# Score matmuls read masked Q and K in place with 32-row contractions, and the stacking DMAs are removed

A Trainium2 kernel in raw Bass, reviewed for correctness before it was run.

## The reference

~~~python
import numpy as np
import jax
import jax.numpy as jnp
def _softmax(x, axis=-1):
    return jax.nn.softmax(x, axis=axis)
def _gelu(x):
    return jax.nn.gelu(x, approximate=True)
def _silu(x):
    return jax.nn.silu(x)
def _sigmoid(x):
    return jax.nn.sigmoid(x)
def _layernorm(x, axis=-1, eps=1e-05):
    m = jnp.mean(x, axis=axis, keepdims=True)
    v = jnp.var(x, axis=axis, keepdims=True)
    return (x - m) / jnp.sqrt(v + eps)
def _scatter_add(tgt, idx, src, axis=0):
    return tgt.at[idx].add(src)
def _segment_sum(src, seg, n):
    return jax.ops.segment_sum(src, seg, n)
kernel_name = 'mk_xattn_ffn_d1_seqx_r8_d8fa98'
def setup_inputs(seed: int=0):
    np.random.seed(seed)
    _w = jnp.asarray
    def _rec_inputs():
        import jax
        import jax.numpy as jnp
        _rk = jax.random.key(seed)
        x = 7.22e-05 + 1 * jax.random.normal(jax.random.fold_in(_rk, 1), (32, 64, 512), jnp.float32)
        _lenS = 64 - jax.random.randint(jax.random.fold_in(_rk, 7), (32,), 0, max(1, 64 // 4) + 1, jnp.int32)
        _lenS2 = 64 - jax.random.randint(jax.random.fold_in(_rk, 8), (32,), 0, max(1, 64 // 4) + 1, jnp.int32)
        _ctx_4096P = jax.random.normal(jax.random.fold_in(_rk, 11), (32, 16, 512), jnp.float32)
        _ctx_4096c = jax.random.dirichlet(jax.random.fold_in(_rk, 511), 0.3 * jnp.ones((16,), jnp.float32), (32, 64))
        _ctx_4096t = jnp.einsum('bsk,bkd->bsd', _ctx_4096c, _ctx_4096P)
        _ctx_4096t = _ctx_4096t * jax.lax.rsqrt(jnp.mean(jnp.square(_ctx_4096t)) + 1e-12) * 0.953939
        ctx_4096 = 4.13588e-05 + 0.999923 * (_ctx_4096t + 0.3 * jax.random.normal(jax.random.fold_in(_rk, 611), (32, 64, 512), jnp.float32))
        return (x, ctx_4096)
    x, ctx_4096 = _rec_inputs()
    def _L0_xattn_setup():
        import jax, jax.numpy as jnp
        import numpy as np
        import math
        D_MODEL = 128
        NHEAD = 16
        MAX_SUP = 4
        DK = D_MODEL // NHEAD
        DM = D_MODEL * MAX_SUP
        B, S = (2, 128)
        key = jax.random.key(seed)
        ks = jax.random.split(key, 12)
        std = 0.02
        inp = {'q': jax.random.normal(ks[0], (B, S, DM), jnp.float32), 'k': jax.random.normal(ks[1], (B, S, DM), jnp.float32), 'v': jax.random.normal(ks[2], (B, S, DM), jnp.float32), 'Wq': jax.random.normal(ks[3], (DM, DM), jnp.float32) * std, 'bq': jnp.zeros((DM,), jnp.float32), 'Wk': jax.random.normal(ks[4], (DM, DM), jnp.float32) * std, 'bk': jnp.zeros((DM,), jnp.float32), 'Wv': jax.random.normal(ks[5], (DM, DM), jnp.float32) * std, 'bv': jnp.zeros((DM,), jnp.float32), 'interference': jax.random.normal(ks[6], (NHEAD, MAX_SUP, MAX_SUP), jnp.float32), 'amp': jnp.ones((1,), jnp.float32), 'Wo': jax.random.normal(ks[7], (DM, DM), jnp.float32) * std, 'bo': jnp.zeros((DM,), jnp.float32)}
        return inp
    _L0_xattn_all = _L0_xattn_setup()
    _L0_xattn_in = {k: v for k, v in _L0_xattn_all.items() if k in ('Wq', 'bq', 'Wk', 'bk', 'Wv', 'bv', 'interference', 'amp', 'Wo', 'bo')}
    del _L0_xattn_all
    def _L0_ffn_setup():
        import jax, jax.numpy as jnp
        import numpy as np
        HIDDEN = 512
        INTER = 1376
        GROUP = 128
        B, S = (4, 256)
        NIB = jnp.uint32(15)
        def _pack_rows(nib):
            r = nib.reshape(-1, 8, nib.shape[-1])
            shifts = (jnp.arange(8, dtype=jnp.uint32) * 4)[None, :, None]
            return jnp.sum(r << shifts, axis=1, dtype=jnp.uint32)
        def _pack_cols(nib):
            r = nib.reshape(nib.shape[0], -1, 8)
            shifts = (jnp.arange(8, dtype=jnp.uint32) * 4)[None, None, :]
            return jnp.sum(r << shifts, axis=2, dtype=jnp.uint32)
        def _dequant(qw, qz, sc, g_idx):
            shifts = jnp.arange(8, dtype=jnp.uint32) * 4
            wq = qw[:, None, :] >> shifts[None, :, None] & NIB
            wq = wq.reshape(-1, qw.shape[1]).astype(jnp.float32)
            zq = qz[:, :, None] >> shifts[None, None, :] & NIB
            zq = zq.reshape(qz.shape[0], -1).astype(jnp.float32) + 1.0
            return sc[g_idx] * (wq - zq[g_idx])
        key = jax.random.key(seed)
        ks = jax.random.split(key, 7)
        n_groups = HIDDEN // GROUP
        n_groups_d = INTER // GROUP
        x = jax.random.normal(ks[0], (B, S, HIDDEN), jnp.float32)
        nib_w_gu = jax.random.randint(ks[1], (HIDDEN, 2 * INTER), 0, 16).astype(jnp.uint32)
        nib_z_gu = jax.random.randint(ks[2], (n_groups, 2 * INTER), 0, 15).astype(jnp.uint32)
        qweight_gu = _pack_rows(nib_w_gu)
        qzeros_gu = _pack_cols(nib_z_gu)
        scales_gu = jax.random.uniform(ks[3], (n_groups, 2 * INTER), jnp.float32, 0.005, 0.02)
        g_idx_gu = jnp.arange(HIDDEN, dtype=jnp.int32) // GROUP
        nib_w_d = jax.random.randint(ks[4], (INTER, HIDDEN), 0, 16).astype(jnp.uint32)
        nib_z_d = jax.random.randint(ks[5], (n_groups_d, HIDDEN), 0, 15).astype(jnp.uint32)
        qweight_down = _pack_rows(nib_w_d)
        qzeros_down = _pack_cols(nib_z_d)
        scales_down = jax.random.uniform(ks[6], (n_groups_d, HIDDEN), jnp.float32, 0.005, 0.02)
        g_idx_down = jnp.arange(INTER, dtype=jnp.int32) // GROUP
        return {'x': x, 'qweight_gu': qweight_gu, 'qzeros_gu': qzeros_gu, 'scales_gu': scales_gu, 'g_idx_gu': g_idx_gu, 'qweight_down': qweight_down, 'qzeros_down': qzeros_down, 'scales_down': scales_down, 'g_idx_down': g_idx_down}
    _L0_ffn_all = _L0_ffn_setup()
    _L0_ffn_in = {k: v for k, v in _L0_ffn_all.items() if k in ('qweight_gu', 'qzeros_gu', 'scales_gu', 'g_idx_gu', 'qweight_down', 'qzeros_down', 'scales_down', 'g_idx_down')}
    del _L0_ffn_all
    return {'x': x, 'ctx_4096': ctx_4096, 'L0_xattn_Wq': _L0_xattn_in['Wq'], 'L0_xattn_bq': _L0_xattn_in['bq'], 'L0_xattn_Wk': _L0_xattn_in['Wk'], 'L0_xattn_bk': _L0_xattn_in['bk'], 'L0_xattn_Wv': _L0_xattn_in['Wv'], 'L0_xattn_bv': _L0_xattn_in['bv'], 'L0_xattn_interference': _L0_xattn_in['interference'], 'L0_xattn_amp': _L0_xattn_in['amp'], 'L0_xattn_Wo': _L0_xattn_in['Wo'], 'L0_xattn_bo': _L0_xattn_in['bo'], 'L0_ffn_qweight_gu': _L0_ffn_in['qweight_gu'], 'L0_ffn_qzeros_gu': _L0_ffn_in['qzeros_gu'], 'L0_ffn_scales_gu': _L0_ffn_in['scales_gu'], 'L0_ffn_g_idx_gu': _L0_ffn_in['g_idx_gu'], 'L0_ffn_qweight_down': _L0_ffn_in['qweight_down'], 'L0_ffn_qzeros_down': _L0_ffn_in['qzeros_down'], 'L0_ffn_scales_down': _L0_ffn_in['scales_down'], 'L0_ffn_g_idx_down': _L0_ffn_in['g_idx_down']}
def reference(x, ctx_4096, L0_xattn_Wq, L0_xattn_bq, L0_xattn_Wk, L0_xattn_bk, L0_xattn_Wv, L0_xattn_bv, L0_xattn_interference, L0_xattn_amp, L0_xattn_Wo, L0_xattn_bo, L0_ffn_qweight_gu, L0_ffn_qzeros_gu, L0_ffn_scales_gu, L0_ffn_g_idx_gu, L0_ffn_qweight_down, L0_ffn_qzeros_down, L0_ffn_scales_down, L0_ffn_g_idx_down):
    import jax
    import jax.numpy as jnp
    def _L0_xattn_ref(q, k, v, Wq, bq, Wk, bk, Wv, bv, interference, amp, Wo, bo):
        import jax, jax.numpy as jnp
        import numpy as np
        import math
        D_MODEL = 128
        NHEAD = 16
        MAX_SUP = 4
        DK = D_MODEL // NHEAD
        DM = D_MODEL * MAX_SUP
        B, S = (2, 128)
        b, s, dm = q.shape
        H, M = (interference.shape[0], interference.shape[1])
        dk = dm // (H * M)
        def proj(x, W, bias):
            y = x @ W.T + bias
            y = y.reshape(b, s, H, dk, M)
            return jnp.transpose(y, (0, 2, 1, 3, 4))
        qh = proj(q, Wq, bq)
        kh = proj(k, Wk, bk)
        vh = proj(v, Wv, bv)
        def interfere(x):
            return x + 0.1 * amp[0] * jnp.einsum('bhsdi,hij->bhsdj', x, interference)
        qh, kh, vh = (interfere(qh), interfere(kh), interfere(vh))
        scores = jnp.einsum('bhqdm,bhkdm->bhqkm', qh, kh) / math.sqrt(dk)
        weights = jax.nn.softmax(scores, axis=3)
        out = jnp.einsum('bhqkm,bhkdm->bhqdm', weights, vh)
        out = jnp.transpose(out, (0, 2, 1, 3, 4)).reshape(b, s, dm)
        return out @ Wo.T + bo
    def _L0_ffn_ref(x, qweight_gu, qzeros_gu, scales_gu, g_idx_gu, qweight_down, qzeros_down, scales_down, g_idx_down):
        import jax, jax.numpy as jnp
        import numpy as np
        HIDDEN = 512
        INTER = 1376
        GROUP = 128
        B, S = (4, 256)
        NIB = jnp.uint32(15)
        def _pack_rows(nib):
            r = nib.reshape(-1, 8, nib.shape[-1])
            shifts = (jnp.arange(8, dtype=jnp.uint32) * 4)[None, :, None]
            return jnp.sum(r << shifts, axis=1, dtype=jnp.uint32)
        def _pack_cols(nib):
            r = nib.reshape(nib.shape[0], -1, 8)
            shifts = (jnp.arange(8, dtype=jnp.uint32) * 4)[None, None, :]
            return jnp.sum(r << shifts, axis=2, dtype=jnp.uint32)
        def _dequant(qw, qz, sc, g_idx):
            shifts = jnp.arange(8, dtype=jnp.uint32) * 4
            wq = qw[:, None, :] >> shifts[None, :, None] & NIB
            wq = wq.reshape(-1, qw.shape[1]).astype(jnp.float32)
            zq = qz[:, :, None] >> shifts[None, None, :] & NIB
            zq = zq.reshape(qz.shape[0], -1).astype(jnp.float32) + 1.0
            return sc[g_idx] * (wq - zq[g_idx])
        w_gu = _dequant(qweight_gu, qzeros_gu, scales_gu, g_idx_gu)
        inter = jnp.einsum('bsh,hf->bsf', x, w_gu)
        gate, up = (inter[..., :INTER], inter[..., INTER:])
        h = jax.nn.silu(gate) * up
        w_d = _dequant(qweight_down, qzeros_down, scales_down, g_idx_down)
        return jnp.einsum('bsf,fh->bsh', h, w_d)
    x = x + _L0_xattn_ref(_layernorm(x, axis=-1), ctx_4096, ctx_4096, L0_xattn_Wq, L0_xattn_bq, L0_xattn_Wk, L0_xattn_bk, L0_xattn_Wv, L0_xattn_bv, L0_xattn_interference, L0_xattn_amp, L0_xattn_Wo, L0_xattn_bo)
    x = x + _L0_ffn_ref(_layernorm(x, axis=-1), L0_ffn_qweight_gu, L0_ffn_qzeros_gu, L0_ffn_scales_gu, L0_ffn_g_idx_gu, L0_ffn_qweight_down, L0_ffn_qzeros_down, L0_ffn_scales_down, L0_ffn_g_idx_down)
    return x
_drawn_inputs = setup_inputs
def setup_inputs(seed=0):
    import zlib
    import numpy as np
    out = dict(_drawn_inputs(seed))
    spreads = {'L0_xattn_bq': (0.0, 0.8),
     'L0_xattn_bk': (0.0, 0.8),
     'L0_xattn_bv': (0.0, 0.1),
     'L0_xattn_bo': (0.0, 0.1)}
    factors = {'L0_xattn_Wq': 4.326, 'L0_xattn_Wk': 4.162}
    for name, (base, spread) in spreads.items():
        noise = np.random.default_rng([zlib.crc32(name.encode()), seed]).standard_normal(out[name].shape)
        drawn = base * np.exp(spread * noise) if base else spread * noise
        out[name] = jnp.asarray(drawn.astype(out[name].dtype))
    for name, factor in factors.items():
        out[name] = (out[name] * factor).astype(out[name].dtype)
    return out
~~~

## The kernel before

This version passed the check below.

Parts that the change does not touch are left out, as marked.

~~~python
from contextlib import ExitStack
import concourse.bass as bass
from concourse import mybir
P = 128
F32 = mybir.dt.float32
F16 = mybir.dt.float16
I32 = mybir.dt.int32
U32 = mybir.dt.uint32
ALU = mybir.AluOpType
ACT = mybir.ActivationFunctionType
AX_X = mybir.AxisListType.X
ABSMAX = bass.bass_isa.ReduceOp.absmax
BATCH, SEQ, DM = 32, 64, 512
HEADS, SUP, DK = 16, 4, 8
INTER, GROUPS_GU, GROUPS_D = 1376, 4, 10
EPS = 1e-5
KB = DM // P
TOK = 256
TILES = TOK // P
NCHUNK = BATCH * SEQ // TOK
NB = TOK // SEQ
SLOTS = NB * HEADS // 4
FB = (INTER + P - 1) // P
UNITS = (FB + 1) // 2
VROW = 2 * 2 * DK + 1
LN_SCALE = 64.0
P_SCALE = 4096.0
TOP = 14
PASSES = ((0, 0), (0, 1), (1, 0))
OT_STEP = 10
T_ORDER = (["x2T0", "x2T1", "xT0", "xT1"] + [f"pT{s}" for s in range(OT_STEP)] + ["oT0"]
           + [f"pT{s}" for s in range(OT_STEP, SLOTS)] + ["oT1", "cT0", "cT1"])
T_USES = len(T_ORDER)
STEPS = SLOTS + 2
SLICES = 2 * STEPS
def width(block):
    return min(P, INTER - P * block)
def reached(engine, semaphore, value):
    if isinstance(value, int) and value <= 0:
        return
    engine.wait_ge(semaphore, value)
def build(nc, x, ctx_in, Wq, bq, Wk, bk, Wv, bv, interference, amp, Wo, bo,
          qw_gu, qz_gu, sc_gu, gi_gu, qw_d, qz_d, sc_d, gi_d, out):
    with ExitStack() as stack:
        def sb(name, shape, dt):
            return stack.enter_context(nc.sbuf_tensor(name, shape, dt))
        def sem(name):
            return stack.enter_context(nc.semaphore(name))
        WT = sb("WT", [P, 4, 2, KB, DM], F16)
        WGU = sb("WGU", [P, 2, KB, 2 * INTER], F16)
        WD = sb("WD", [P, 2, FB, DM], F16)
# ... lines 52 to 59 left out
        vareps = sb("vareps", [P, 4], F32)
        rstd = sb("rstd", [P, 4], F32)
        negmax = sb("negmax", [P, 2, 8], F32)
        osum = sb("osum", [P, 2, 8, DK], F32)
        rinv = sb("rinv", [P, 2, 8], F32)
        arena_bytes = 105 * 1024
        arena = sb("arena", [P, arena_bytes // 4], F32)
        at = [0]
        def carve(nbytes, dt, start=None):
            a = at[0] if start is None else start
            if start is None:
                at[0] += nbytes
            assert a % 4 == 0 and nbytes % 4 == 0 and a + nbytes <= arena_bytes, (a, nbytes)
            v = arena[:, a // 4:(a + nbytes) // 4]
            return v if dt == F32 else v.bitcast(dt)
        qstack = carve(16384, F16).rearrange("p (h n) -> p h n", h=HEADS)
        kstack = carve(16384, F16).rearrange("p (h n) -> p h n", h=HEADS)
        xin = carve(4096, F32).rearrange("p (t n) -> p t n", t=TILES)
        cin = carve(4096, F32).rearrange("p (t n) -> p t n", t=TILES)
        x2 = carve(4096, F32).rearrange("p (t n) -> p t n", t=TILES)
        xln = carve(4096, F32).rearrange("p (t n) -> p t n", t=TILES)
        actT = carve(4096, F16).rearrange("p (s k t) -> p s k t", s=2, k=KB)
        x2T = carve(4096, F16).rearrange("p (s k t) -> p s k t", s=2, k=KB)
        masked = carve(8192, F16).rearrange("p (r s n v t) -> p r s n v t", r=2, s=2, n=8, v=2)
        vsb = carve(2 * 2 * HEADS * VROW * 2, F16).rearrange("p (r q h n) -> p r q h n", r=2, q=2, h=HEADS)
        vv_words = carve(NB * 2 * HEADS * VROW * 2, F32)
        vv = vv_words.bitcast(F16).rearrange("p (b q h n) -> p b q h n", b=NB, q=2, h=HEADS)
        pring = carve(4096, F32).rearrange("p (r n) -> p r n", r=2)
        phl = carve(4096, F16).rearrange("p (r s n) -> p r s n", r=2, s=2)
        obuf = carve(2048, F32).rearrange("p (r n) -> p r n", r=2)
        hbuf = carve(4096, F32).rearrange("p (r n) -> p r n", r=2)
        hT = carve(FB * TOK * 2 * 2, F16).rearrange("p (s f t) -> p s f t", s=2, f=FB)
        wraw = carve(32768, F32, 0).rearrange("p (w g n) -> p w g n", w=4, g=KB)
        qw_bytes = FB * DM * 4
        qw_st = [carve(qw_bytes, U32, 32768 + i * qw_bytes) for i in range(2)]
        so = 32768 + 2 * qw_bytes
        tmat = carve(2048, F32, so).rearrange("p (g n) -> p g n", g=KB)
        maskm = carve(512, F32, so + 2048)
        iv = carve(64, F32, so + 2560)
# ... lines 99 to 114 left out
        bank = [stack.enter_context(nc.psum_tensor(f"bank{i}", [P, 512], F32)) for i in range(8)]
        SB, TB, JB, GB, UB = bank[0:2], bank[2:4], bank[4:6], bank[6], bank[7]
        MX = small[:, 0:10]
        MR = small[:, 10:20]
        BD = small[:, 20:31]
        PW = small[:, 31:42]
        SC = small[:, 42:53]
        IV = small[:, 53:64]
        KQ, KK, KV, KSM, KWO, KTANH, KH, KY = (small[:, 64 + i:65 + i] for i in range(8))
        T1, T2, T3, T4 = (small[:, 72 + i:73 + i] for i in range(4))
        MASK = small[:, 76:80]
        AMP = small[:, 80:81]
        GID = small[:, 81:82]
        NHALF = small[:, 82:83]
        BQR = small[:, 84:92]
        MXC = small[:, 92:92 + NCHUNK]
        bvx = zd
        S = {n: sem(n) for n in (
            "w_loaded", "wo_permuted", "const_loaded", "ctxm_loaded0", "ctxm_loaded1", "sc_loaded", "qwg_loaded", "qwu_loaded", "qwd_loaded", "gi_loaded",
            "pool_const", "pool_iv", "dve_setup", "t_ready", "fold_done", "fold_evicted", "bias_done", "bias_evicted",
            "max_ready", "max_all", "scale_ready", "whi_done", "wlo_done", "cmax_done",
            "sczu_done", "d_int", "d_sub", "d_w", "d_hi", "d_lo", "prep_done", "zero_done",
            "x_loaded", "ctx_loaded", "k_stacked", "q_stacked", "v_stacked", "y_stored0", "y_stored1",
            "tr_done", "proj_done", "s_done", "pv_done", "wo_done", "g_done", "u_done", "d_done",
            "t_hi", "qk_evicted", "v_hi", "exp_done", "tanh_done", "h_hi",
            "t_lo", "m_hi", "qm_ready", "v_evicted", "v_lo", "max_done", "sub_done", "o_step", "o_ready",
            "x2_part", "x2_ready", "ln_step", "ln_var", "xln_ready", "x2ln_ready", "g_freed", "h_ready", "y_ready",
            "ln_rstd", "h_lo")}
        tile_rows = lambda a: a.rearrange("b s n -> (b s) n").rearrange("(c t p) n -> c p t n", p=P, t=TILES)
        x_d, c_d, y_d = tile_rows(x), tile_rows(ctx_in), tile_rows(out)
        def ap(base, part, nparts, off, dims):
            a = base[part:part + nparts]
            return bass.AP(a.tensor, a.offset + off, [list(a.ap[0])] + [list(d) for d in dims])
        def t_at(c, name):
            if name.startswith("cT") and isinstance(c, int) and c < 0:
                return int(name[2:]) + 1
            if isinstance(c, int) and c == NCHUNK:
                return t_at(c - 1, f"cT{name[-1]}")
            return c * T_USES + T_ORDER.index(name) + 1
        def stack_dmas(e, c, which):
            dst, parts, name, base = ((kstack, (0, 0, 1, 1), "k_stacked", 0) if which == "k" else
                                      (qstack, (0, 1, 0, 1), "q_stacked", 2))
            for G in range(2):
                e.wait_ge(S["qm_ready"], 4 * c + base + G + 1)
                for r, part in enumerate(parts):
                    for a in range(4):
                        e.dma_start(ap(dst, 32 * r, 32, (8 * G + a) * 512, [(4 * 512, 2), (1, 512)]),
                                    ap(masked[:, G], 32 * a, 32, part * 1024, [(512, 2), (1, 512)])
                                    ).then_inc(S[name], 16)
        def v_dmas(e, c):
            for t in range(TILES):
                e.wait_ge(S["v_lo"], 2 * c + t + 1)
                for bb in range(2):
                    for q in range(2):
                        e.dma_start(vv[64 * q:64 * q + 64, 2 * t + bb, q, :, :],
                                    vsb[64 * bb:64 * bb + 64, t, q, :, :]).then_inc(S["v_stacked"], 16)
        def sync_chunk(e, c, first=False, last=False):
            reached(e, S["s_done"], SLOTS * c)
            stack_dmas(e, c, "k")
            reached(e, S["pv_done"], SLOTS * c)
            v_dmas(e, c)
            if not last:
                e.wait_ge(S["tr_done"], t_at(c - 1, "cT1"))
                e.dma_start(cin, c_d[c + 1]).then_inc(S["ctx_loaded"], 16)
            stack_dmas(e, c, "q")
            if not first:
                store(e, c - 1)
            if not last:
                e.wait_ge(S["x2_ready"], 2 * c + 2)
                e.dma_start(xin, x_d[c + 1]).then_inc(S["x_loaded"], 16)
        def store(e, f):
            for t in range(TILES):
                e.wait_ge(S["y_ready"], 2 * f + t + 1)
                e.dma_start(y_d[f, :, t, :], x2[:, t, :]).then_inc(S[f"y_stored{t}"], 16)
        def sync_setup(e):
            for w, a in enumerate((Wq, Wk, Wv, Wo)):
                e.dma_start(wraw[:, w], a.rearrange("(g p) n -> p g n", p=P)).then_inc(S["w_loaded"], 16)
            for g in range(KB):
                for a in range(4):
                    h = 4 * g + a
# ... lines 195 to 198 left out
            for i, b in enumerate((bq, bk)):
                e.dma_start(BQR[:, 4 * i:4 * i + 4], b.rearrange("(g p) -> p g", p=P), allow_slow_non_contiguous=True).then_inc(S["const_loaded"], 16)
            e.dma_start(bo_row[:, :], bo.partition_broadcast(P)).then_inc(S["const_loaded"], 16)
            e.dma_start(bv_row[:, 0:KB], bv.rearrange("(g p) -> p g", p=P), allow_slow_non_contiguous=True).then_inc(S["const_loaded"], 16)
            for c in range(NCHUNK):
                reached(e, S["cmax_done"], c - 1)
                e.dma_start(cmax_st[:, c % 2].rearrange("p (t n) -> p t n", t=TILES), c_d[c]).then_inc(S[f"ctxm_loaded{c % 2}"], 16)
            e.dma_start(scgu[0:GROUPS_GU, :], sc_gu).then_inc(S["sc_loaded"], 16)
            e.dma_start(scd[0:GROUPS_D, :], sc_d).then_inc(S["sc_loaded"], 16)
            def rows(src, dst, s, r0, blocks, nrow, c0, cols, step, name):
                e.dma_start(bass.AP(dst.tensor, dst[s:s + 1].offset, [[dst.ap[0][0] * 8, nrow], [cols, blocks], [1, cols]]),
                            bass.AP(src.tensor, src.offset + r0 * step + c0, [[step, nrow], [16 * step, blocks], [1, cols]])
# ... lines 211 to 219 left out
            e.dma_start(zraw[0:GROUPS_D, 0:DM // 8], qz_d).then_inc(S["gi_loaded"], 16)
            e.wait_ge(S["d_int"], 3 * KB)
            whole = FB - 1
            tail_rows = (INTER - whole * P) // 8
# ... lines 224 to 228 left out
        GU_COLS = [(0, 512), (512, 512), (1024, 352)]
        dequant_units = [(kb, half, c0, n) for half in range(2) for kb in range(KB) for c0, n in GU_COLS]
        ND = len(dequant_units)
        def pe_setup(e):
# ... lines 233 to 235 left out
            for w in range(4):
                banks = bank[4 * (w % 2):4 * (w % 2) + 4]
                reached(e, S["fold_evicted"], w - 1)
                for cb in range(KB):
                    for g in range(KB):
# ... lines 241 to 243 left out
                        else:
                            if cb == 0 and g == 0:
                                e.wait_ge(S["wo_permuted"], 1)
                            mm = e.transpose(banks[cb][:, g * P:(g + 1) * P], wop[g][:, cb * P:(cb + 1) * P], ident[:, :])
                mm.then_inc(S["fold_done"], 1)
            e.wait_ge(S["fold_evicted"], 4)
            e.wait_ge(S["const_loaded"], 16 * 21)
# ... lines 251 to 255 left out
            for g in range(KB):
                mm = e.matmul(bank[1][:, g * P:(g + 1) * P], bvx[:, g * P:(g + 1) * P], tmat[:, g, :],
                              start=True, stop=True)
            mm.then_inc(S["bias_done"], 1)
            e.wait_ge(S["prep_done"], 1)
            for n, (kb, half, c0, cols) in enumerate(dequant_units):
# ... lines 262 to 265 left out
            for fb in range(FB):
                m = width(fb)
                gather(e, ND + fb, hot_d[0:GROUPS_D, fb * P:fb * P + m], scd[0:GROUPS_D, :], zd[0:GROUPS_D, :], m, DM)
        def gather(e, n, hot, scales, zeros, rows, cols):
            reached(e, S["d_w"], n - 1)
            e.matmul(bank[2 + 2 * (n % 2)][0:rows, 0:cols], hot, zeros, start=True, stop=True)
            e.matmul(bank[3 + 2 * (n % 2)][0:rows, 0:cols], hot, scales, start=True, stop=True).then_inc(S["sczu_done"], 1)
        def t_free(e, c, name):
            n = t_at(c, name)
            reached(e, S["t_hi"], n - 2)
            reached(e, S["t_lo"], n - 2)
            return TB[(T_ORDER.index(name)) % 2]
        def pe_transpose_tiles(e, c, kind, src, ready, count):
            for t in range(TILES):
                name = f"{kind}{t}"
                tb = t_free(e, c, name)
                e.wait_ge(ready, count(t))
                for kb in range(KB):
                    mm = e.transpose(tb[:, kb * P:(kb + 1) * P], src[:, t, kb * P:(kb + 1) * P], ident[:, :])
                mm.then_inc(S["tr_done"], 1)
        def pe_project(e, w, G, jb):
            for g2 in range(2):
                g = 2 * G + g2
                n = 0
                for kb in range(KB):
                    for sp, mp in PASSES:
                        mm = e.matmul(jb[:, g2 * TOK:(g2 + 1) * TOK], WT[:, w, sp, kb, g * P:(g + 1) * P],
                                      actT[:, mp, kb, :], start=(n == 0), stop=(n == 11))
                        n += 1
            mm.then_inc(S["proj_done"], 1)
        def pe_rows(e, w, t, jb, done):
            n = 0
            for kb in range(KB):
                for sp, mp in PASSES:
                    mm = e.matmul(jb[:, :], actT[:, sp, kb, t * P:(t + 1) * P], WT[:, w, mp, kb, :],
                                  start=(n == 0), stop=(n == 11))
                    n += 1
            mm.then_inc(done, 1)
        def pe_ffn(e, f):
            for u in range(UNITS):
                blocks = range(2 * u, min(2 * u + 2, FB))
                for half, pb in ((0, GB), (1, UB)):
                    if u >= 1:
                        e.wait_ge(S["g_freed" if half == 0 else "h_ready"], UNITS * f + u)
                    for i, fb in enumerate(blocks):
                        m = width(fb)
                        n = 0
                        for kb in range(KB):
                            for sp, mp in PASSES:
# ... lines 315 to 317 left out
                                if i == len(blocks) - 1 and n == 11:
                                    mm.then_inc(S["g_done" if half == 0 else "u_done"], 1)
                                n += 1
                                yield 1
            for t, pb in ((0, GB), (1, UB)):
                e.wait_ge(S["g_freed" if t == 0 else "h_ready"], UNITS * (f + 1))
                n = 0
                for fb in range(FB):
# ... lines 326 to 328 left out
                    for sp, mp in PASSES:
# ... lines 330 to 332 left out
                        if n == 3 * FB:
                            mm.then_inc(S["d_done"], 1)
                        yield 2
        def pe_chunk(e, c, first=False, last=False):
# ... lines 337 to 353 left out
                pe_project(e, 0, G, JB[G])
            ffn = iter(()) if first else pe_ffn(e, f)
            total = 12 * 2 * FB + 2 * 2 * 3 * FB
            spent, due = [0], [0]
            def ffn_slice():
                due[0] += 1
                while spent[0] < total * due[0] / SLICES:
                    cost = next(ffn, None)
                    if cost is None:
                        break
                    spent[0] += cost
            for step in range(STEPS):
                if step < SLOTS:
                    s = step
                    if s == 0:
                        e.wait_ge(S["k_stacked"], 512 * (c + 1))
                        e.wait_ge(S["q_stacked"], 512 * (c + 1))
                    reached(e, S["sub_done"], SLOTS * c + s - 1)
                    b, g = s // 4, s % 4
                    for i in range(4):
                        h = 4 * g + i
                        mm = e.matmul(SB[s % 2][:, i * P:(i + 1) * P], qstack[:, h, b * P:(b + 1) * P],
                                      kstack[:, h, b * P:(b + 1) * P], start=True, stop=True)
                    mm.then_inc(S["s_done"], 1)
                ffn_slice()
                if 1 <= step <= SLOTS:
                    s = step - 1
                    tb = t_free(e, c, f"pT{s}")
                    e.wait_ge(S["exp_done"], SLOTS * c + s + 1)
                    for i in range(4):
                        mm = e.transpose(tb[:, i * P:(i + 1) * P], pring[:, s % 2, i * P:(i + 1) * P], ident[:, :])
                    mm.then_inc(S["tr_done"], 1)
                ffn_slice()
                if step >= 2:
                    s = step - 2
                    b, g = s // 4, s % 4
                    if s == 0:
                        e.wait_ge(S["v_stacked"], 128 * (c + 1))
                    if s < 2:
                        e.wait_ge(S["qk_evicted"], 4 * c + 3 + s)
                    else:
                        reached(e, S["o_ready"], SLOTS * c + s - 1)
                    e.wait_ge(S["t_lo"], t_at(c, f"pT{s}"))
                    for i in range(4):
                        for part in range(2):
                            mm = e.matmul(JB[s % 2][:, i * 2 * VROW:(i + 1) * 2 * VROW], phl[:, s % 2, part, i * P:(i + 1) * P],
                                          vv[:, b, :, 4 * g + i, :], start=(part == 0), stop=(part == 1))
                    mm.then_inc(S["pv_done"], 1)
                if step == OT_STEP:
                    pe_o_transpose(e, c, 0)
            for _ in ffn:
                pass
            pe_o_transpose(e, c, 1)
            e.wait_ge(S["t_lo"], t_at(c, "oT1"))
            for t in range(TILES):
                reached(e, S["o_ready"], SLOTS * c + SLOTS - 1 + t)
                pe_rows(e, 3, t, JB[t], S["wo_done"])
            if not last:
                pe_transpose_tiles(e, c, "cT", cin, S["ctx_loaded"], lambda t: 16 * (c + 2))
        def pe_o_transpose(e, c, pair):
            tb = t_free(e, c, f"oT{pair}")
            e.wait_ge(S["o_ready"], SLOTS * c + 8 * pair + 8)
            for b2 in range(2):
                for hh in range(2):
                    k = 2 * b2 + hh
                    mm = e.transpose(tb[:, k * P:(k + 1) * P], obuf[:, b2, hh * P:(hh + 1) * P], ident[:, :])
            mm.then_inc(S["tr_done"], 1)
        def halves(name):
            tb = TB[T_ORDER.index(name) % 2]
# ... lines 423 to 435 left out
        def act_hi(e, c, name):
# ... lines 437 to 441 left out
            else:
                ins = e.activation(dst[0], src, ACT.Copy, scale=scale)
            ins.then_inc(S["t_hi"], 1)
        def dve_lo(e, c, name):
            e.wait_ge(S["t_hi"], t_at(c, name))
# ... lines 447 to 450 left out
            else:
                ins = e.scalar_tensor_tensor(dst[1], src, scale, dst[0], ALU.mult, ALU.subtract)
            ins.then_inc(S["t_lo"], 1)
        def ffn_slots():
            total = 12 * 2 * FB + 2 * 2 * 3 * FB
# ... lines 456 to 464 left out
        G_AT, U_AT, D_AT = ffn_slots()
        def act_setup(e):
            for w in range(4):
                e.wait_ge(S["fold_done"], w + 1)
                for cb in range(KB):
                    ins = e.activation(wraw[:, w, cb], bank[4 * (w % 2) + cb][:, :], ACT.Copy)
                ins.then_inc(S["fold_evicted"], 1)
            e.wait_ge(S["bias_done"], 1)
            e.activation(bv_row[:, :], bank[1][:, :], ACT.Copy)
# ... lines 474 to 486 left out
        def act_qk(e, c, i, w, G):
            e.wait_ge(S["proj_done"], 6 * c + i + 1)
            if w == 1:
                if not (isinstance(c, int) and c == 0):
                    e.wait_ge(S["tr_done"], t_at(c - 1, f"pT{SLOTS - 2 + G}"))
            else:
                e.wait_ge(S["v_lo"], 2 * c + G + 1)
            for g2 in range(2):
                g = 2 * G + g2
                ins = e.activation(pring[:, G, g2 * TOK:(g2 + 1) * TOK], JB[G][:, g2 * TOK:(g2 + 1) * TOK], ACT.Identity,
                                   bias=bqk[:, w, g:g + 1], scale=(KQ if w == 0 else KK))
            ins.then_inc(S["qk_evicted"], 1)
        def act_ffn(e, f, slot):
            for u in range(UNITS):
# ... lines 501 to 507 left out
                                 scale=KTANH[0:m]).then_inc(S["tanh_done"], 1)
                if U_AT[u] + 1 == slot:
                    e.wait_ge(S["h_ready"], UNITS * f + u + 1)
                    e.activation(hT[0:m, 0, 2 * u:2 * u + blocks, :].rearrange("p a t -> p (a t)"),
                                 hbuf[0:m, u % 2, 0:cols], ACT.Copy).then_inc(S["h_hi"], 1)
        def act_chunk(e, c, first=False, last=False):
            f = None if first else c - 1
            if first:
                act_hi(e, -1, "cT0"), act_hi(e, -1, "cT1")
            act_qk(e, c, 0, 1, 0)
            act_qk(e, c, 1, 1, 1)
            if not first:
                act_hi(e, c, "x2T0"), act_hi(e, c, "x2T1")
            for t in range(TILES):
                e.wait_ge(S["v_evicted"], 2 * c + t + 1)
                reached(e, S["v_stacked"], 128 * c)
                e.activation(ap(vsb[:, t], 0, P, 0, [(VROW, HEADS), (HEADS * VROW, 2), (1, 16)]),
                             pring[:, t, :].rearrange("p (h q n) -> p h q n", h=HEADS, q=2), ACT.Copy).then_inc(S["v_hi"], 1)
            act_hi(e, c, "xT0"), act_hi(e, c, "xT1")
            act_qk(e, c, 4, 0, 0)
            act_qk(e, c, 5, 0, 1)
            for step in range(STEPS + 1):
                if not first:
                    act_ffn(e, f, 2 * step - 1)
                if step == OT_STEP + 1:
                    act_hi(e, c, "oT0")
                if 1 <= step <= SLOTS:
                    s = step - 1
                    reached(e, S["pv_done"], SLOTS * c + s - 1)
                    act_hi(e, c, f"pT{s}")
                if not first:
                    act_ffn(e, f, 2 * step)
                if step < SLOTS:
                    e.wait_ge(S["sub_done"], SLOTS * c + step + 1)
                    e.activation(pring[:, step % 2, :], pring[:, step % 2, :], ACT.Exp, scale=KSM).then_inc(S["exp_done"], 1)
            act_hi(e, c, "oT1")
# ... lines 544 to 546 left out
        n_setup = [0]
        def link(e, ins):
            n_setup[0] += 1
            ins.then_inc(S["dve_setup"], 1)
            e.wait_ge(S["dve_setup"], n_setup[0])
        def dve_setup(e):
# ... lines 553 to 570 left out
            for g in range(KB):
                ins = e.tensor_tensor(tmat[:, g, :].rearrange("p (a m d) -> p a m d", a=4, m=4),
                                      maskm.rearrange("p (a m d) -> p a m d", a=4, m=4),
                                      ap(iv, 0, P, 4 * g, [(0, 4), (1, 4), (0, 8)]), ALU.mult)
            ins.then_inc(S["t_ready"], 1)
            e.wait_ge(S["w_loaded"], 64)
            for g in range(KB):
                for hh in range(2):
                    for j in range(2):
                        ins = e.tensor_copy(wop[g][:, (2 * hh + j) * P:(2 * hh + j + 1) * P].rearrange("p (h q d) -> p h q d", h=8, q=2),
                                            ap(wraw[:, 3, g], 0, P, 256 * hh + j, [(32, 8), (2, 2), (4, 8)]))
            ins.then_inc(S["wo_permuted"], 1)
            e.wait_ge(S["fold_evicted"], 4)
            for w in range(4):
                e.tensor_reduce(MX[:, w:w + 1], wraw[:, w], mybir.AxisListType.XY, ALU.max, apply_absolute_value=True)
            e.wait_ge(S["fold_evicted"], 4)
            for c in range(NCHUNK):
                e.wait_ge(S[f"ctxm_loaded{c % 2}"], 16 * (c // 2 + 1))
                e.tensor_reduce(MXC[:, c:c + 1], cmax_st[:, c % 2], AX_X, ALU.max,
                                apply_absolute_value=True).then_inc(S["cmax_done"], 1)
            e.wait_ge(S["cmax_done"], NCHUNK)
            e.tensor_reduce(MX[:, 4:5], MXC, AX_X, ALU.max)
# ... lines 593 to 595 left out
            for g in range(KB):
                ins = e.tensor_copy(bvx[:, g * P:(g + 1) * P], ap(bv_row, 0, P, g, [(0, P)]))
            ins.then_inc(S["t_ready"], 1)
            e.wait_ge(S["bias_evicted"], 1)
            e.tensor_reduce(MX[:, 5:6], bqk[:, 0, :], AX_X, ALU.max, apply_absolute_value=True)
            e.tensor_reduce(MX[:, 6:7], bqk[:, 1, :], AX_X, ALU.max, apply_absolute_value=True)
            e.tensor_reduce(MX[:, 7:8], bv_row[:, :], AX_X, ALU.max, apply_absolute_value=True).then_inc(S["max_ready"], 1)
            e.wait_ge(S["max_all"], 1)
            link(e, e.tensor_copy(BD[:, 0:5], MR[:, 0:5]))
# ... lines 605 to 614 left out
            link(e, e.tensor_scalar(IV.bitcast(I32), PW.bitcast(I32), float(-(TOP << 23)), None, ALU.add))
            def product(dst, terms, factor):
                link(e, e.tensor_scalar(dst, terms[0], factor, None, ALU.mult))
                for t in terms[1:]:
# ... lines 619 to 630 left out
            link(e, e.tensor_scalar(bqk[:, 1, :], bqk[:, 1, :], sc(8), None, ALU.mult))
            e.tensor_scalar(bv_row[:, :], bv_row[:, :], sc(9), None, ALU.mult).then_inc(S["scale_ready"], 1)
            for w in range(4):
                e.wait_ge(S["whi_done"], w + 1)
                e.scalar_tensor_tensor(WT[:, w, 1], wraw[:, w], sc(w), WT[:, w, 0], ALU.mult, ALU.subtract).then_inc(S["wlo_done"], 1)
            def prepare(groups, rows, cols, hot, zdst, count):
                e.wait_ge(S["gi_loaded"], count)
                link(e, e.tensor_copy(hot[0:groups, 0:rows], gidx[0:groups, 0:rows].bitcast(I32)))
# ... lines 639 to 646 left out
                link(e, ins)
                e.tensor_scalar(zdst[0:groups, 0:cols], zint[0:groups, 0:cols], 1.0, None, ALU.add).then_inc(S["prep_done"], 1)
            prepare(GROUPS_GU, DM, 2 * INTER, hot_gu, zgu, 32)
            prepare(GROUPS_D, INTER, DM, hot_d, zd, 64)
# ... lines 651 to 659 left out
            for fb in range(FB):
                m = width(fb)
                dve_dequant(e, ND + fb, qw_st[0][0:m, fb * DM:(fb + 1) * DM], m, DM, SC[0:m, 6:7],
                            [WD[0:m, i, fb, :] for i in range(2)])
        def dve_dequant(e, n, src, rows, cols, scale, dst):
            k = n % 2
            e.tensor_scalar(wint[k][0:rows, 0:cols], src, smalli[0:rows, 1:2].bitcast(U32), 15,
# ... lines 667 to 669 left out
            w = dq[n % 4][0:rows, 0:cols]
            e.tensor_tensor(w, wint[k][0:rows, 0:cols], bank[2 + 2 * k][0:rows, 0:cols], ALU.subtract).then_inc(S["d_sub"], 1)
            e.wait_ge(S["d_sub"], n + 1)
            e.scalar_tensor_tensor(w, w, scale, bank[3 + 2 * k][0:rows, 0:cols], ALU.mult, ALU.mult).then_inc(S["d_w"], 1)
            e.wait_ge(S["d_hi"], n + 1)
            e.tensor_tensor(dst[1], w, dst[0], ALU.subtract).then_inc(S["d_lo"], 1)
        def ln_stats(e, c, k, src):
            e.bn_stats(stats[:, k, :], src).then_inc(S["ln_step"], 1)
            e.wait_ge(S["ln_step"], 8 * c + 2 * k + 1)
            e.memset(T4, 0.0)
            e.bn_aggr(mv[:, k, :], stats[:, k, :]).then_inc(S["ln_step"], 1)
            e.wait_ge(S["ln_step"], 8 * c + 2 * k + 2)
            e.tensor_scalar(vareps[:, k:k + 1], mv[:, k, 1:2], EPS, LN_SCALE ** -2, ALU.add, ALU.mult).then_inc(S["ln_var"], 1)
        def ln_apply(e, c, k, src, done):
            e.wait_ge(S["ln_rstd"], 4 * c + k + 1)
            e.tensor_scalar(xln[:, k % 2, :], src, mv[:, k, 0:1], rstd[:, k:k + 1], ALU.subtract, ALU.mult).then_inc(done, 1)
        def dve_mask(e, c, n, w, G):
            e.wait_ge(S["qk_evicted"], 4 * c + n + 1)
            if w == 1:
                reached(e, S["q_stacked"], 512 * c)
            else:
                e.wait_ge(S["k_stacked"], 512 * (c + 1))
            src = pring[:, G, :].rearrange("p (n t) -> p n t", n=8)
            for v in range(2):
                mk = MASK[:, 2 * w + v:2 * w + v + 1]
                ins = e.tensor_scalar(masked[:, G, 0, :, v, :], src, mk, None, ALU.mult)
            ins.then_inc(S["m_hi"], 1)
            e.wait_ge(S["m_hi"], 4 * c + n + 1)
            for v in range(2):
                mk = MASK[:, 2 * w + v:2 * w + v + 1]
                ins = e.scalar_tensor_tensor(masked[:, G, 1, :, v, :], src, mk, masked[:, G, 0, :, v, :], ALU.mult, ALU.subtract)
            ins.then_inc(S["qm_ready"], 1)
        def dve_o(e, c, s):
            b, g = s // 4, s % 4
            jb = JB[s % 2]
            e.wait_ge(S["pv_done"], SLOTS * c + s + 1)
            k = s % 2
            for j in range(2):
                e.tensor_reduce(osum[64 * j:64 * j + 64, k, :, :], ap(jb, 64 * j, 64, 8 * j, [(VROW, 8), (1, 8), (16, 2)]), AX_X, ALU.add)
            e.reciprocal(rinv[:, k, :], ap(jb, 0, P, VROW - 1, [(VROW, 8)])).then_inc(S["o_step"], 1)
            e.wait_ge(S["o_step"], SLOTS * c + s + 1)
            if s == 8:
                e.wait_ge(S["tr_done"], t_at(c, "oT0"))
            if s == 0:
                reached(e, S["tr_done"], t_at(c - 1, "oT1") if not (isinstance(c, int) and c == 0) else 0)
            e.tensor_tensor(obuf[:, b % 2, 64 * g:64 * g + 64].rearrange("p (n d) -> p n d", n=8), osum[:, k],
                            ap(rinv, 0, P, 8 * k, [(1, 8), (0, 8)]), ALU.mult).then_inc(S["o_ready"], 1)
        def dve_ffn(e, f, slot):
            for u in range(UNITS):
                blocks = min(2, FB - 2 * u)
                m, cols = width(2 * u), blocks * TOK
                hb = hbuf[0:m, u % 2, 0:cols]
                if G_AT[u] == slot:
                    e.wait_ge(S["tanh_done"], UNITS * f + u + 1)
                    e.scalar_tensor_tensor(hb, hb, 1.0, GB[0:m, 0:cols], ALU.add, ALU.mult).then_inc(S["g_freed"], 1)
                if U_AT[u] == slot:
                    e.wait_ge(S["u_done"], UNITS * f + u + 1)
                    e.wait_ge(S["g_freed"], UNITS * f + u + 1)
                    e.scalar_tensor_tensor(hb, hb, KH[0:m], UB[0:m, 0:cols], ALU.mult, ALU.mult).then_inc(S["h_ready"], 1)
            for t in range(TILES):
                if D_AT[t] == slot:
                    e.wait_ge(S["d_done"], 2 * f + t + 1)
                    e.scalar_tensor_tensor(x2[:, t, :], (GB, UB)[t][:, :], KY, x2[:, t, :], ALU.mult, ALU.add).then_inc(S["y_ready"], 1)
        def dve_chunk(e, c, first=False, last=False):
            f = None if first else c - 1
            if first:
                dve_lo(e, -1, "cT0"), dve_lo(e, -1, "cT1")
            e.wait_ge(S["x_loaded"], 16 * (c + 1))
            for t in range(TILES):
                ln_stats(e, c, t, xin[:, t, :])
# ... lines 740 to 743 left out
            for t in range(TILES):
# ... lines 745 to 747 left out
                e.tensor_tensor(ap(vsb[:, t], 0, P, 16, [(VROW, HEADS), (HEADS * VROW, 2), (1, 16)]),
                                pring[:, t, :].rearrange("p (h q n) -> p h q n", h=HEADS, q=2),
                                ap(vsb[:, t], 0, P, 0, [(VROW, HEADS), (HEADS * VROW, 2), (1, 16)]), ALU.subtract).then_inc(S["v_lo"], 1)
            for t in range(TILES):
                if not first:
# ... lines 753 to 757 left out
            for step in range(STEPS + 1):
# ... lines 759 to 762 left out
                if step < SLOTS:
                    s = step
                    src = SB[s % 2][:, :].rearrange("p (n k) -> p n k", n=8)
                    e.wait_ge(S["s_done"], SLOTS * c + s + 1)
                    e.tensor_reduce(negmax[:, s % 2, :], src, AX_X, ALU.max, negate=True).then_inc(S["max_done"], 1)
                    e.wait_ge(S["max_done"], SLOTS * c + s + 1)
                    if s >= 2:
                        e.wait_ge(S["tr_done"], t_at(c, f"pT{s - 2}"))
                    e.tensor_tensor(pring[:, s % 2, :].rearrange("p (n k) -> p n k", n=8), src,
                                    ap(negmax, 0, P, 8 * (s % 2), [(1, 8), (0, 64)]), ALU.add).then_inc(S["sub_done"], 1)
                if step == OT_STEP + 1:
                    dve_lo(e, c, "oT0")
# ... lines 775 to 792 left out
        def pool_setup(e):
            e.iota(smalli[:, 0:1], [[0, 1]], base=0, channel_multiplier=1)
            e.iota(eye4, [[1, 4]], base=0, channel_multiplier=0, allow_small_or_imprecise_dtypes=True).then_inc(S["pool_iv"], 1)
            e.memset(ident[:, :], 0.0).then_inc(S["zero_done"], 1)
            e.memset(maskm, 1.0).then_inc(S["zero_done"], 1)
# ... lines 798 to 813 left out
        def pool_ffn(e, f):
            for u in range(UNITS):
# ... lines 816 to 818 left out
                e.wait_ge(S["h_hi"], UNITS * f + u + 1)
                e.tensor_tensor(flat(1), hbuf[0:m, u % 2, 0:cols], flat(0), ALU.subtract).then_inc(S["h_lo"], 1)
        block = stack.enter_context(nc.Block())
        ready = ["setup_pe", "setup_act", "setup_dve", "setup_pool"]
        R = {n: sem(n) for n in ready}
# ... lines 824 to 889 left out
_INS = ["x", "ctx_4096", "L0_xattn_Wq", "L0_xattn_bq", "L0_xattn_Wk", "L0_xattn_bk", "L0_xattn_Wv", "L0_xattn_bv",
# ... lines 891 to 893 left out
def kernel(**inputs):
# ... lines 895 to 899 left out
    for name in _INS:
        a = np.ascontiguousarray(inputs[name])
        arrays[f"in_{name}"] = a
        args.append(nc.dram_tensor(f"in_{name}", a.shape, mybir.dt.from_np(a.dtype), kind="ExternalInput").ap())
    out = nc.dram_tensor("out_y", (BATCH, SEQ, DM), F32, kind="ExternalOutput").ap()
# ... lines 905 to 908 left out
~~~

## The change

The change drops the SBUF-to-SBUF DMAs that stacked the fp16 high and low halves of Q and K into 128-row operands. VectorE now writes the masked halves straight into `qm` and `km`. TensorE forms each score block in three accumulated passes over the 32 rows of a head. Each slot now takes the four heads that share one 32-row strip, so the PV operand and the output scatter are re-indexed to match. The V copies are merged from eight DMAs per chunk to four, and the runtime buffers take less of the arena.

~~~diff
--- before.py
+++ after.py
@@ -71,17 +71,16 @@
                 at[0] += nbytes
             assert a % 4 == 0 and nbytes % 4 == 0 and a + nbytes <= arena_bytes, (a, nbytes)
             v = arena[:, a // 4:(a + nbytes) // 4]
             return v if dt == F32 else v.bitcast(dt)
-        qstack = carve(16384, F16).rearrange("p (h n) -> p h n", h=HEADS)
-        kstack = carve(16384, F16).rearrange("p (h n) -> p h n", h=HEADS)
+        qm = carve(8192, F16).rearrange("p (s n v t) -> p s n v t", s=2, n=KB * NB, v=2)
+        km = carve(8192, F16).rearrange("p (s n v t) -> p s n v t", s=2, n=KB * NB, v=2)
         xin = carve(4096, F32).rearrange("p (t n) -> p t n", t=TILES)
         cin = carve(4096, F32).rearrange("p (t n) -> p t n", t=TILES)
         x2 = carve(4096, F32).rearrange("p (t n) -> p t n", t=TILES)
         xln = carve(4096, F32).rearrange("p (t n) -> p t n", t=TILES)
         actT = carve(4096, F16).rearrange("p (s k t) -> p s k t", s=2, k=KB)
         x2T = carve(4096, F16).rearrange("p (s k t) -> p s k t", s=2, k=KB)
-        masked = carve(8192, F16).rearrange("p (r s n v t) -> p r s n v t", r=2, s=2, n=8, v=2)
         vsb = carve(2 * 2 * HEADS * VROW * 2, F16).rearrange("p (r q h n) -> p r q h n", r=2, q=2, h=HEADS)
         vv_words = carve(NB * 2 * HEADS * VROW * 2, F32)
         vv = vv_words.bitcast(F16).rearrange("p (b q h n) -> p b q h n", b=NB, q=2, h=HEADS)
         pring = carve(4096, F32).rearrange("p (r n) -> p r n", r=2)
@@ -133,9 +132,9 @@
             "w_loaded", "wo_permuted", "const_loaded", "ctxm_loaded0", "ctxm_loaded1", "sc_loaded", "qwg_loaded", "qwu_loaded", "qwd_loaded", "gi_loaded",
             "pool_const", "pool_iv", "dve_setup", "t_ready", "fold_done", "fold_evicted", "bias_done", "bias_evicted",
             "max_ready", "max_all", "scale_ready", "whi_done", "wlo_done", "cmax_done",
             "sczu_done", "d_int", "d_sub", "d_w", "d_hi", "d_lo", "prep_done", "zero_done",
-            "x_loaded", "ctx_loaded", "k_stacked", "q_stacked", "v_stacked", "y_stored0", "y_stored1",
+            "x_loaded", "ctx_loaded", "v_stacked", "y_stored0", "y_stored1",
             "tr_done", "proj_done", "s_done", "pv_done", "wo_done", "g_done", "u_done", "d_done",
             "t_hi", "qk_evicted", "v_hi", "exp_done", "tanh_done", "h_hi",
             "t_lo", "m_hi", "qm_ready", "v_evicted", "v_lo", "max_done", "sub_done", "o_step", "o_ready",
             "x2_part", "x2_ready", "ln_step", "ln_var", "xln_ready", "x2ln_ready", "g_freed", "h_ready", "y_ready",
@@ -150,34 +149,21 @@
                 return int(name[2:]) + 1
             if isinstance(c, int) and c == NCHUNK:
                 return t_at(c - 1, f"cT{name[-1]}")
             return c * T_USES + T_ORDER.index(name) + 1
-        def stack_dmas(e, c, which):
-            dst, parts, name, base = ((kstack, (0, 0, 1, 1), "k_stacked", 0) if which == "k" else
-                                      (qstack, (0, 1, 0, 1), "q_stacked", 2))
-            for G in range(2):
-                e.wait_ge(S["qm_ready"], 4 * c + base + G + 1)
-                for r, part in enumerate(parts):
-                    for a in range(4):
-                        e.dma_start(ap(dst, 32 * r, 32, (8 * G + a) * 512, [(4 * 512, 2), (1, 512)]),
-                                    ap(masked[:, G], 32 * a, 32, part * 1024, [(512, 2), (1, 512)])
-                                    ).then_inc(S[name], 16)
         def v_dmas(e, c):
-            for t in range(TILES):
-                e.wait_ge(S["v_lo"], 2 * c + t + 1)
-                for bb in range(2):
-                    for q in range(2):
-                        e.dma_start(vv[64 * q:64 * q + 64, 2 * t + bb, q, :, :],
-                                    vsb[64 * bb:64 * bb + 64, t, q, :, :]).then_inc(S["v_stacked"], 16)
+            e.wait_ge(S["v_lo"], 2 * c + 2)
+            row = HEADS * VROW
+            for bb in range(2):
+                for q in range(2):
+                    e.dma_start(ap(vv, 64 * q, 64, (2 * bb + q) * row, [(4 * row, 2), (1, row)]),
+                                ap(vsb, 64 * bb, 64, q * row, [(2 * row, 2), (1, row)])).then_inc(S["v_stacked"], 16)
         def sync_chunk(e, c, first=False, last=False):
-            reached(e, S["s_done"], SLOTS * c)
-            stack_dmas(e, c, "k")
             reached(e, S["pv_done"], SLOTS * c)
             v_dmas(e, c)
             if not last:
                 e.wait_ge(S["tr_done"], t_at(c - 1, "cT1"))
                 e.dma_start(cin, c_d[c + 1]).then_inc(S["ctx_loaded"], 16)
-            stack_dmas(e, c, "q")
             if not first:
                 store(e, c - 1)
             if not last:
                 e.wait_ge(S["x2_ready"], 2 * c + 2)
@@ -365,16 +351,18 @@
             for step in range(STEPS):
                 if step < SLOTS:
                     s = step
                     if s == 0:
-                        e.wait_ge(S["k_stacked"], 512 * (c + 1))
-                        e.wait_ge(S["q_stacked"], 512 * (c + 1))
+                        e.wait_ge(S["qm_ready"], 4 * c + 4)
                     reached(e, S["sub_done"], SLOTS * c + s - 1)
-                    b, g = s // 4, s % 4
-                    for i in range(4):
-                        h = 4 * g + i
-                        mm = e.matmul(SB[s % 2][:, i * P:(i + 1) * P], qstack[:, h, b * P:(b + 1) * P],
-                                      kstack[:, h, b * P:(b + 1) * P], start=True, stop=True)
+                    b, a = s // 4, s % 4
+                    rows = slice(32 * a, 32 * a + 32)
+                    for i in range(KB):
+                        for n, (qp, kp) in enumerate(PASSES):
+                            mm = e.matmul(SB[s % 2][:, i * P:(i + 1) * P],
+                                          qm[rows, qp, NB * i + b, :, :].rearrange("p v t -> p (v t)"),
+                                          km[rows, kp, NB * i + b, :, :].rearrange("p v t -> p (v t)"),
+                                          start=(n == 0), stop=(n == 2))
                     mm.then_inc(S["s_done"], 1)
                 ffn_slice()
                 if 1 <= step <= SLOTS:
                     s = step - 1
@@ -385,20 +373,20 @@
                     mm.then_inc(S["tr_done"], 1)
                 ffn_slice()
                 if step >= 2:
                     s = step - 2
-                    b, g = s // 4, s % 4
+                    b, a = s // 4, s % 4
                     if s == 0:
-                        e.wait_ge(S["v_stacked"], 128 * (c + 1))
+                        e.wait_ge(S["v_stacked"], 64 * (c + 1))
                     if s < 2:
                         e.wait_ge(S["qk_evicted"], 4 * c + 3 + s)
                     else:
                         reached(e, S["o_ready"], SLOTS * c + s - 1)
                     e.wait_ge(S["t_lo"], t_at(c, f"pT{s}"))
                     for i in range(4):
                         for part in range(2):
                             mm = e.matmul(JB[s % 2][:, i * 2 * VROW:(i + 1) * 2 * VROW], phl[:, s % 2, part, i * P:(i + 1) * P],
-                                          vv[:, b, :, 4 * g + i, :], start=(part == 0), stop=(part == 1))
+                                          vv[:, b, :, 4 * i + a, :], start=(part == 0), stop=(part == 1))
                     mm.then_inc(S["pv_done"], 1)
                 if step == OT_STEP:
                     pe_o_transpose(e, c, 0)
             for _ in ffn:
@@ -519,9 +507,9 @@
             if not first:
                 act_hi(e, c, "x2T0"), act_hi(e, c, "x2T1")
             for t in range(TILES):
                 e.wait_ge(S["v_evicted"], 2 * c + t + 1)
-                reached(e, S["v_stacked"], 128 * c)
+                reached(e, S["v_stacked"], 64 * c)
                 e.activation(ap(vsb[:, t], 0, P, 0, [(VROW, HEADS), (HEADS * VROW, 2), (1, 16)]),
                              pring[:, t, :].rearrange("p (h q n) -> p h q n", h=HEADS, q=2), ACT.Copy).then_inc(S["v_hi"], 1)
             act_hi(e, c, "xT0"), act_hi(e, c, "xT1")
             act_qk(e, c, 4, 0, 0)
@@ -684,24 +672,23 @@
             e.wait_ge(S["ln_rstd"], 4 * c + k + 1)
             e.tensor_scalar(xln[:, k % 2, :], src, mv[:, k, 0:1], rstd[:, k:k + 1], ALU.subtract, ALU.mult).then_inc(done, 1)
         def dve_mask(e, c, n, w, G):
             e.wait_ge(S["qk_evicted"], 4 * c + n + 1)
-            if w == 1:
-                reached(e, S["q_stacked"], 512 * c)
-            else:
-                e.wait_ge(S["k_stacked"], 512 * (c + 1))
+            if n == 0:
+                reached(e, S["s_done"], SLOTS * c)
+            dst = (qm, km)[w][:, :, 8 * G:8 * G + 8]
             src = pring[:, G, :].rearrange("p (n t) -> p n t", n=8)
             for v in range(2):
                 mk = MASK[:, 2 * w + v:2 * w + v + 1]
-                ins = e.tensor_scalar(masked[:, G, 0, :, v, :], src, mk, None, ALU.mult)
+                ins = e.tensor_scalar(dst[:, 0, :, v, :], src, mk, None, ALU.mult)
             ins.then_inc(S["m_hi"], 1)
             e.wait_ge(S["m_hi"], 4 * c + n + 1)
             for v in range(2):
                 mk = MASK[:, 2 * w + v:2 * w + v + 1]
-                ins = e.scalar_tensor_tensor(masked[:, G, 1, :, v, :], src, mk, masked[:, G, 0, :, v, :], ALU.mult, ALU.subtract)
+                ins = e.scalar_tensor_tensor(dst[:, 1, :, v, :], src, mk, dst[:, 0, :, v, :], ALU.mult, ALU.subtract)
             ins.then_inc(S["qm_ready"], 1)
         def dve_o(e, c, s):
-            b, g = s // 4, s % 4
+            b, a = s // 4, s % 4
             jb = JB[s % 2]
             e.wait_ge(S["pv_done"], SLOTS * c + s + 1)
             k = s % 2
             for j in range(2):
@@ -711,10 +698,11 @@
             if s == 8:
                 e.wait_ge(S["tr_done"], t_at(c, "oT0"))
             if s == 0:
                 reached(e, S["tr_done"], t_at(c - 1, "oT1") if not (isinstance(c, int) and c == 0) else 0)
-            e.tensor_tensor(obuf[:, b % 2, 64 * g:64 * g + 64].rearrange("p (n d) -> p n d", n=8), osum[:, k],
-                            ap(rinv, 0, P, 8 * k, [(1, 8), (0, 8)]), ALU.mult).then_inc(S["o_ready"], 1)
+            e.tensor_tensor(ap(obuf, 0, P, 256 * (b % 2) + 16 * a, [(64, 4), (8, 2), (1, 8)]),
+                            osum[:, k].rearrange("p (h q) d -> p h q d", q=2),
+                            ap(rinv, 0, P, 8 * k, [(2, 4), (1, 2), (0, 8)]), ALU.mult).then_inc(S["o_ready"], 1)
         def dve_ffn(e, f, slot):
             for u in range(UNITS):
                 blocks = min(2, FB - 2 * u)
                 m, cols = width(2 * u), blocks * TOK
~~~

## The check

The check is the build for the chip, then a run in the instruction-level simulator with its race detector on. The run must end, and the outputs must be finite and agree with the reference within bounds. The ways it can end:

A. it passes
B. a data race: two accesses to the same memory (SBUF, PSUM or DRAM) that nothing orders, a PSUM bank conflict among them
C. a semaphore race: a wait that different increments can meet, or an increment or clear that is not ordered with a wait and can change what the wait sees
D. deadlock or hang: instructions wait on each other for ever, whether the build finds the cycle, the simulator stops, or the run times out
E. NaN or inf turns up in an output or on the way
F. wrong values: finite, but they differ from the reference by more than the check allows
G. a read of memory that was never written or still holds another tile's data, or an access out of bounds
H. the build refuses the kernel: no space, an operand or instruction that the hardware rules do not allow, or a check of the builder such as low-precision accumulation
I. the chip stops the program with an error

## The review, before the run

**Score operands.** `src` splits 512 columns into n = 4·g2 + b. The destination slice starts at 8·G, so the index is 4·(2G+g2) + b = `NB * i + b`, with i the row group of the weights. Head 4i+a sits on rows 32a, which is what the old DMAs copied with `32 * a`. The (v, t) columns merge contiguously to 128. Both halves, both v, all 16 n and all t are written, so no byte is left unwritten.

**Ordering of `qm`/`km`.**
- RAW: each `dve_mask` increments `qm_ready` once, four per chunk, and PE waits `4 * c + 4`. The low half waits `m_hi` for the high half.
- WAR: DVE waits `s_done` at `SLOTS * c` when n is 0. There are 16 increments per chunk, each on a step's last matmul. DVE also waited for every `s_done` of the previous chunk during its steps.
- The removed `k_stacked` wait guarded only `masked`, which no longer exists.
- `pring` is still safe. The subtraction waits `s_done`, and PE reached it only after all four masks.

**PSUM.** Each 128-column block runs start, accumulate, stop before the next block. A later start clears bits over the bank but not data, as the Trainium skill's PSUM page says, so finished blocks survive. Bank reuse at distance two is held by `sub_done`. One step uses one row strip and one bank, so two row strips never write one bank without a wait between them.

**V copies.** In `vv` the b stride is 2·row, so block (2t+bb, q) starts at (2·bb+q)·row + 4·row·t, as written. The source is q·row + 2·row·t, also right. Four DMAs of 16 give 64, matching `64 * (c + 1)` on PE and `64 * c` on ACT. `v_lo` at `2 * c + 2` covers both tiles, and `pv_done` protects `vv`. The next batch cannot start before PE consumed this one, so the count is unambiguous.

**Output mapping.** Head 4i+a belongs at 16·(4i+a) + 8q + d = 64i + 16a + 8q + d. The new pattern has base `16 * a` and steps 64, 8, 1. `rinv` uses 2i+q, which matches `(h q)`. PV reads `4 * i + a`. Three free dimensions on `tensor_tensor` already appear in `tmat` and in the V low half. The obuf waits at s = 0 and s = 8 keep their meaning.

**Deadlock.** Sync now waits for less. `v_lo` depends on a context tile loaded one chunk earlier, and `store` no longer sits behind Q stacking. No wait was added that points forward.

**Numerics.** Only the low·low product is lost, about 2^-22 relative. This is the same three-pass split as the projections.

**Arena.** Every runtime buffer moved down.
- `xin`/`cin` go from 32768–40960 to 16384–24576, from over `qw_st[0]` to over `wraw`. DVE finishes with `wraw` before dequantisation, and ACT's reads are chained through `whi_done`.
- `vsb`/`vv` go from 65536–78208, over `qw_st[1]` and `tmat`, to 40960–53632, over `qw_st[0]`. `qw_st[0]` is read last, for the down weights.
- The initial fill of `vv` and of the ones column is not shown. It is safe if it follows the whole DVE setup, which the `setup_*` semaphores suggest. It would race if it waited only for the up half.

**Least trust.** The score matmul at a = 3 starts at partition 96 with no explicit tile position. The TensorE page allows starts at 0/32/64/96 for 32-row tiles, so the hardware takes it. A narrower builder rule would refuse it. The hidden fill of `vv` comes second.

A 67%, B 8%, C 1%, D 3%, E 1%, F 4%, G 1%, H 14%, I 1%.

Forecast: A

## The result

The version passed the check.

## Which parts matter

Each of these was run through the same check:

- the change without its part at lines 389 to 400 (from `b, g = s // 4, s % 4`) of the kernel before: deadlocked ("DeadlockException: Deadlock detected! / simulate(): machine quiescent with 12 timeline(s) still parked — deadlock: /   core 0 I-145: parked on SemWait { wait: SyncWait { sync_type: semaphore, id: 161, ant_name: Some("x2_ready"), wait_mode: sem_ge_imm, wait_value: Some(2), wait_reg: None }, receive_overhead_ns: 0 }")

## Why

**The V count, which a run decides.** `v_dmas` now issues four DMAs per chunk, each adding 16 to `v_stacked`, so a chunk adds 64. PE waits `64 * (c + 1)` and ACT waits `64 * c`.

The run that left out the PV part kept `128 * (c + 1)` on PE and deadlocked. In chunk 0, sync issues its four V copies first and `v_stacked` reaches 64. Sync then comes to `e.wait_ge(S["x2_ready"], 2 * c + 2)`, which is 2 for c = 0 and matches the printed park. PE, at step 2 with s = 0, waits for 128. The missing 64 come from sync's V copies of chunk 1, which stand behind that `x2_ready` wait.

PE's `wo_done` matmuls stand after all PV work. The lines that raise `x2_ready` are left out, but it presumably follows the attention output. PE thus waits for sync's next chunk, and sync waits for PE's current one. The tool names 12 parked timelines and prints only this one, so PE's park is read from the code.

That part also holds the `4 * i + a` index of `vv`. The deadlock came first, so the run says nothing about the index alone.

**Head order.** A slot now holds heads 4i+a instead of 4g+i. Three places must agree: the `qm`/`km` rows and `NB * i + b`, the PV index, and the scatter with base `16 * a` and steps 64, 8, 1. Head 4i+a occupies columns 64i + 16a onward, so they do agree. Keeping the old contiguous 64-column output would put finite values in the wrong heads (not run).

**`qm` and `km` in place.** PE waits `qm_ready` at `4 * c + 4`, and each of the four masks adds one after its last low-half write. For the next overwrite, DVE has already waited for all 16 `s_done` of the previous chunk in its step loop. The new `reached(e, S["s_done"], SLOTS * c)` therefore repeats an order that DVE's program order gives. A PE wait of `4 * c + 3` would let the scores read the last Q group in flight (not run).

**PSUM accumulation.** Each block i finishes its three passes before the next block starts. A start clears written-bits over the whole bank but not data, so finished blocks keep their values. With the pass loop outside the block loop, on a chip a later block's start would clear the bits of open blocks, and their second pass would overwrite (not run). Bank reuse is two slots apart, held by `sub_done` at `SLOTS * c + s - 1`.

**V source.** `e.wait_ge(S["v_lo"], 2 * c + 2)` covers both tiles, because each merged DMA reads both. Waiting for one tile would leave the second racing (not run).

**Arena.** Removing 24 KiB of net space moves every later buffer down over setup staging. `pring` to `hT` now lie at 53632–79232, over the end of `qw_st[0]`, all of `qw_st[1]` after 55296, and part of `tmat`. The initial fills and setup barriers are in left-out lines. The pass with the race detector on shows no unordered overlap, but the printed lines do not show which wait provides that.

The evidence does not settle how much error margin remains after the low·low product is dropped.

## On a chip

A pass in the simulator does not show how the array overlaps 32-row score matmuls from different strips. The Trainium skill's PSUM page says two row tiles writing one bank and quadrant collide; the code alternates `SB[s % 2]` and gates reuse with `sub_done`, so no such pair should meet. No chip run is shown.

## The review in hindsight

The forecast was right. The step of the review that a run bears on is the count "Four DMAs of 16 give 64, matching `64 * (c + 1)` on PE and `64 * c` on ACT". The run with the old PV part shows that a mismatch there hangs the kernel. Working the output address as 64i + 16a + 8q + d and matching it to the PV index checked the head order, which no separate run tests.

The largest doubt, H at 14%, was a builder rule against a matmul starting at partition 96. The build accepted it.

One real gap is in the arena section. It says "Every runtime buffer moved down" but works out only `xin`/`cin` and `vsb`/`vv`. `pring`, `phl`, `obuf`, `hbuf` and `hT` also moved, and `hT` went from 92544–103808, above `tmat`, to 67968–79232, over `qw_st[1]` and the start of `tmat`. The carve sizes give these numbers, and the overlap deserved the same check.

## What to carry to other kernels

When DMAs are merged or split, recount the increments per trip and compare them with every wait on that semaphore in every engine. One wait left at the old total stopped this kernel, because the missing increments stood behind the waiter's own later work. When the grouping of heads changes, check the operand index, the second matmul's index and the output address against one formula. When buffers in a carved arena shrink or are removed, recompute every offset after them and check each against the staging it now covers.
